# PSUM bank rotation in the attention step, the layout of the transposed softmax weights for the second batch pair, and the order of work on ScalarE and VectorE

A Trainium2 kernel in raw Bass, reviewed for correctness before it was run.

## The reference

~~~python
import numpy as np
import jax
import jax.numpy as jnp
def _softmax(x, axis=-1):
    return jax.nn.softmax(x, axis=axis)
def _gelu(x):
    return jax.nn.gelu(x, approximate=True)
def _silu(x):
    return jax.nn.silu(x)
def _sigmoid(x):
    return jax.nn.sigmoid(x)
def _layernorm(x, axis=-1, eps=1e-05):
    m = jnp.mean(x, axis=axis, keepdims=True)
    v = jnp.var(x, axis=axis, keepdims=True)
    return (x - m) / jnp.sqrt(v + eps)
def _scatter_add(tgt, idx, src, axis=0):
    return tgt.at[idx].add(src)
def _segment_sum(src, seg, n):
    return jax.ops.segment_sum(src, seg, n)
kernel_name = 'mk_xattn_seq_d1_seqx_r8_ae25a0'
def setup_inputs(seed: int=0):
    np.random.seed(seed)
    _w = jnp.asarray
    def _rec_inputs():
        import jax
        import jax.numpy as jnp
        _rk = jax.random.key(seed)
        x = 7.22e-05 + 1 * jax.random.normal(jax.random.fold_in(_rk, 1), (64, 64, 128), jnp.float32)
        _lenS = 64 - jax.random.randint(jax.random.fold_in(_rk, 7), (64,), 0, max(1, 64 // 4) + 1, jnp.int32)
        _lenS2 = 64 - jax.random.randint(jax.random.fold_in(_rk, 8), (64,), 0, max(1, 64 // 4) + 1, jnp.int32)
        _ctx_768P = jax.random.normal(jax.random.fold_in(_rk, 11), (64, 16, 96), jnp.float32)
        _ctx_768c = jax.random.dirichlet(jax.random.fold_in(_rk, 511), 0.3 * jnp.ones((16,), jnp.float32), (64, 64))
        _ctx_768t = jnp.einsum('bsk,bkd->bsd', _ctx_768c, _ctx_768P)
        _ctx_768t = _ctx_768t * jax.lax.rsqrt(jnp.mean(jnp.square(_ctx_768t)) + 1e-12) * 0.953939
        ctx_768 = 0.000651243 + 0.998673 * (_ctx_768t + 0.3 * jax.random.normal(jax.random.fold_in(_rk, 611), (64, 64, 96), jnp.float32))
        return (x, ctx_768)
    x, ctx_768 = _rec_inputs()
    def _L0_xattn_setup():
        import jax, jax.numpy as jnp
        import numpy as np
        HEADS = 16
        D_HEAD = 64
        EPS = 1e-05
        def _ln(x, g, b):
            m = jnp.mean(x, axis=-1, keepdims=True)
            v = jnp.var(x, axis=-1, keepdims=True)
            return (x - m) * jax.lax.rsqrt(v + EPS) * g + b
        def _attn(xq, xc, Wq, Wk, Wv, Wo, bo):
            B, N, _ = xq.shape
            S = xc.shape[1]
            q = (xq @ Wq).reshape(B, N, HEADS, D_HEAD)
            k = (xc @ Wk).reshape(B, S, HEADS, D_HEAD)
            v = (xc @ Wv).reshape(B, S, HEADS, D_HEAD)
            scale = D_HEAD ** (-0.5)
            scores = jnp.einsum('bnhd,bshd->bhns', q, k) * scale
            attn = jax.nn.softmax(scores, axis=-1)
            out = jnp.einsum('bhns,bshd->bnhd', attn, v).reshape(B, N, HEADS * D_HEAD)
            return out @ Wo + bo
        def _geglu_ff(x, Wp, bp, Wf, bf):
            h = x @ Wp + bp
            a, gate = jnp.split(h, 2, axis=-1)
            return a * jax.nn.gelu(gate, approximate=False) @ Wf + bf
        key = jax.random.key(seed)
        ks = jax.random.split(key, 16)
        dim, ctx, inner, ffin = (128, 96, HEADS * D_HEAD, 4 * 128)
        def w(k, i, o):
            return jax.random.normal(k, (i, o), jnp.float32) * i ** (-0.5)
        inp = {'x': jax.random.normal(ks[0], (4, 256, dim), jnp.float32), 'context': jax.random.normal(ks[1], (4, 77, ctx), jnp.float32), 'Wq1': w(ks[2], dim, inner), 'Wk1': w(ks[3], dim, inner), 'Wv1': w(ks[4], dim, inner), 'Wo1': w(ks[5], inner, dim), 'bo1': jnp.zeros((dim,), jnp.float32), 'Wq2': w(ks[6], dim, inner), 'Wk2': w(ks[7], ctx, inner), 'Wv2': w(ks[8], ctx, inner), 'Wo2': w(ks[9], inner, dim), 'bo2': jnp.zeros((dim,), jnp.float32), 'Wp': w(ks[10], dim, 2 * ffin), 'bp': jnp.zeros((2 * ffin,), jnp.float32), 'Wf': w(ks[11], ffin, dim), 'bf': jnp.zeros((dim,), jnp.float32), 'g1': jnp.ones((dim,), jnp.float32), 'b1': jnp.zeros((dim,), jnp.float32), 'g2': jnp.ones((dim,), jnp.float32), 'b2': jnp.zeros((dim,), jnp.float32), 'g3': jnp.ones((dim,), jnp.float32), 'b3': jnp.zeros((dim,), jnp.float32)}
        return inp
    _L0_xattn_all = _L0_xattn_setup()
    _L0_xattn_in = {k: v for k, v in _L0_xattn_all.items() if k in ('Wq1', 'Wk1', 'Wv1', 'Wo1', 'bo1', 'Wq2', 'Wk2', 'Wv2', 'Wo2', 'bo2', 'Wp', 'bp', 'Wf', 'bf', 'g1', 'b1', 'g2', 'b2', 'g3', 'b3')}
    del _L0_xattn_all
    return {'x': x, 'ctx_768': ctx_768, 'L0_xattn_Wq1': _L0_xattn_in['Wq1'], 'L0_xattn_Wk1': _L0_xattn_in['Wk1'], 'L0_xattn_Wv1': _L0_xattn_in['Wv1'], 'L0_xattn_Wo1': _L0_xattn_in['Wo1'], 'L0_xattn_bo1': _L0_xattn_in['bo1'], 'L0_xattn_Wq2': _L0_xattn_in['Wq2'], 'L0_xattn_Wk2': _L0_xattn_in['Wk2'], 'L0_xattn_Wv2': _L0_xattn_in['Wv2'], 'L0_xattn_Wo2': _L0_xattn_in['Wo2'], 'L0_xattn_bo2': _L0_xattn_in['bo2'], 'L0_xattn_Wp': _L0_xattn_in['Wp'], 'L0_xattn_bp': _L0_xattn_in['bp'], 'L0_xattn_Wf': _L0_xattn_in['Wf'], 'L0_xattn_bf': _L0_xattn_in['bf'], 'L0_xattn_g1': _L0_xattn_in['g1'], 'L0_xattn_b1': _L0_xattn_in['b1'], 'L0_xattn_g2': _L0_xattn_in['g2'], 'L0_xattn_b2': _L0_xattn_in['b2'], 'L0_xattn_g3': _L0_xattn_in['g3'], 'L0_xattn_b3': _L0_xattn_in['b3']}
def reference(x, ctx_768, L0_xattn_Wq1, L0_xattn_Wk1, L0_xattn_Wv1, L0_xattn_Wo1, L0_xattn_bo1, L0_xattn_Wq2, L0_xattn_Wk2, L0_xattn_Wv2, L0_xattn_Wo2, L0_xattn_bo2, L0_xattn_Wp, L0_xattn_bp, L0_xattn_Wf, L0_xattn_bf, L0_xattn_g1, L0_xattn_b1, L0_xattn_g2, L0_xattn_b2, L0_xattn_g3, L0_xattn_b3):
    import jax
    import jax.numpy as jnp
    def _L0_xattn_ref(x, context, Wq1, Wk1, Wv1, Wo1, bo1, Wq2, Wk2, Wv2, Wo2, bo2, Wp, bp, Wf, bf, g1, b1, g2, b2, g3, b3):
        import jax, jax.numpy as jnp
        import numpy as np
        HEADS = 16
        D_HEAD = 64
        EPS = 1e-05
        def _ln(x, g, b):
            m = jnp.mean(x, axis=-1, keepdims=True)
            v = jnp.var(x, axis=-1, keepdims=True)
            return (x - m) * jax.lax.rsqrt(v + EPS) * g + b
        def _attn(xq, xc, Wq, Wk, Wv, Wo, bo):
            B, N, _ = xq.shape
            S = xc.shape[1]
            q = (xq @ Wq).reshape(B, N, HEADS, D_HEAD)
            k = (xc @ Wk).reshape(B, S, HEADS, D_HEAD)
            v = (xc @ Wv).reshape(B, S, HEADS, D_HEAD)
            scale = D_HEAD ** (-0.5)
            scores = jnp.einsum('bnhd,bshd->bhns', q, k) * scale
            attn = jax.nn.softmax(scores, axis=-1)
            out = jnp.einsum('bhns,bshd->bnhd', attn, v).reshape(B, N, HEADS * D_HEAD)
            return out @ Wo + bo
        def _geglu_ff(x, Wp, bp, Wf, bf):
            h = x @ Wp + bp
            a, gate = jnp.split(h, 2, axis=-1)
            return a * jax.nn.gelu(gate, approximate=False) @ Wf + bf
        x = _attn(_ln(x, g1, b1), _ln(x, g1, b1), Wq1, Wk1, Wv1, Wo1, bo1) + x
        x = _attn(_ln(x, g2, b2), context, Wq2, Wk2, Wv2, Wo2, bo2) + x
        x = _geglu_ff(_ln(x, g3, b3), Wp, bp, Wf, bf) + x
        return x
    x = _L0_xattn_ref(x, ctx_768, L0_xattn_Wq1, L0_xattn_Wk1, L0_xattn_Wv1, L0_xattn_Wo1, L0_xattn_bo1, L0_xattn_Wq2, L0_xattn_Wk2, L0_xattn_Wv2, L0_xattn_Wo2, L0_xattn_bo2, L0_xattn_Wp, L0_xattn_bp, L0_xattn_Wf, L0_xattn_bf, L0_xattn_g1, L0_xattn_b1, L0_xattn_g2, L0_xattn_b2, L0_xattn_g3, L0_xattn_b3)
    return x
_drawn_inputs = setup_inputs
def setup_inputs(seed=0):
    import zlib
    import numpy as np
    out = dict(_drawn_inputs(seed))
    spreads = {'L0_xattn_bo1': (0.0, 0.1),
     'L0_xattn_bo2': (0.0, 0.1),
     'L0_xattn_bp': (0.0, 0.1),
     'L0_xattn_bf': (0.0, 0.1),
     'L0_xattn_g1': (1.0, 0.2),
     'L0_xattn_b1': (0.0, 0.1),
     'L0_xattn_g2': (1.0, 0.2),
     'L0_xattn_b2': (0.0, 0.355),
     'L0_xattn_g3': (1.0, 0.2),
     'L0_xattn_b3': (0.0, 0.1)}
    factors = {}
    for name, (base, spread) in spreads.items():
        noise = np.random.default_rng([zlib.crc32(name.encode()), seed]).standard_normal(out[name].shape)
        drawn = base * np.exp(spread * noise) if base else spread * noise
        out[name] = jnp.asarray(drawn.astype(out[name].dtype))
    for name, factor in factors.items():
        out[name] = (out[name] * factor).astype(out[name].dtype)
    return out
~~~

## The kernel before

This version passed the check below.

Parts that the change does not touch are left out, as marked.

~~~python
import concourse.bass as bass
from concourse import mybir
from concourse.alu_op_type import AluOpType as ALU
from contextlib import ExitStack
def xattn_block(nc, x, ctx_in, Wq1, Wk1, Wv1, Wo1, bo1, Wq2, Wk2, Wv2, Wo2, bo2, Wp, bp, Wf, bf,
                g1, b1, g2, b2, g3, b3, out):
    f32 = mybir.dt.float32
    f32r = mybir.dt.float32r
    ACT = mybir.ActivationFunctionType
    AX = mybir.AxisListType
    B, N, D = x.shape
    DC = ctx_in.shape[2]
    INNER = Wq1.shape[1]
    DH = 64
    H = INNER // DH
    HP = H // 2
    FF = Wf.shape[0]
    GB = 4
    PP = GB // 2
    GT = GB * N
    NG = B // GB
    NPAIR = B // 2
    SCALE = DH ** -0.5
    EPS = 1e-5
    HALF = H // 2 * N
    TF = H * GT // 512
    NCH = FF // 128
    PARTS = ((0, 0), (1, 0), (0, 1))
    DK = (D, DC)
    A2, FFK = NG, 2 * NG
    OUT_SPLIT = (range(8), range(8, 11), range(11, H))
    stack = ExitStack()
    with stack:
        def sb(name, shape, dt=f32):
            return stack.enter_context(nc.sbuf_tensor(name, shape, dt))
        def sem(name):
            return stack.enter_context(nc.semaphore(name))
        xs = sb("xs", [128, NPAIR, D])
        ident = sb("ident", [128, 128])
        AW = [[sb(f"AW{a}{s}", [128, H, D], f32r) for s in "hl"] for a in range(2)]
        OW = [[sb(f"OW{a}{s}", [128, H, D], f32r) for s in "hl"] for a in range(2)]
# ... lines 42 to 71 left out
        with ExitStack() as region:
            def rb(name, shape, dt=f32):
                return region.enter_context(nc.sbuf_tensor(name, shape, dt))
# ... lines 75 to 85 left out
        with ExitStack() as region:
            T = [rb(f"T{s}", [128, GB, H, N], f32r) for s in "hl"]
            U = [rb(f"U{s}", [128, H, GT], f32r) for s in "hl"]
# ... lines 89 to 94 left out
        ps_s = [stack.enter_context(nc.psum_tensor(f"ps_s{i}", [128, 512], f32)) for i in range(2)]
        ring = [stack.enter_context(nc.psum_tensor(f"ring{i}", [128, 512], f32)) for i in range(5)]
        ps_m = stack.enter_context(nc.psum_tensor("ps_m", [128, 512], f32))
# ... lines 98 to 159 left out
        def pairs(K):
            return xs[:, bass.ds(PP * K, PP), :]
        def phase(K, a):
            return K // NG if isinstance(K, int) else a
        def steps(eng, step, before_last=None):
# ... lines 165 to 178 left out
        def known(J):
            return J if isinstance(J, int) else NG // 2
        def prep_plan(a):
            first = (0, 1, 8, 9)
            return ([("T", 4 * q, wT[a][w]) for w in range(3) for q in range(2)]
                    + [("A", n, AW[a]) for n in first] + [("O", n, OW[a]) for n in first])
        def DKW(a, i):
            return (DK[a], D, DK[a])[i // 2]
        def first_t_bank(K, i):
            return ring[(10 + i if K == 0 else 36 + i) % 5]
        t_bank = (ring[1], ring[2], ring[3], ring[4], ring[0], ps_s[0], ps_s[1], ps_m)
        def pt_bank(K, p, q):
            if p == 0:
                return ring[q]
            return ring[1 + q] if known(K) == FFK - 1 else ps_s[q]
        def prep_bank(m):
            return ring[(m if m < 10 else 8 + m) % 5]
        def u_bank(p, c):
            return ring[((2 if p == 0 else 16) + c) % 5]
        def u_src(p, c, a):
            return u_bank(p, c)[0:DK[a], :].rearrange("d (h n) -> d h n", n=N)
        def u_dst(s, p, c, a):
            t = 128 * p + 64 * (c // 2)
            return U[s][0:DK[a], c % 2:H:2, t:t + N]
        block = stack.enter_context(nc.Block())
        @block.sync
        def _(sp):
            xv = x.rearrange("(t b) n d -> (b n) t d", b=2)
            ov = out.rearrange("(t b) n d -> (b n) t d", b=2)
            def load_w(a, w, src):
                if w == 3:
                    sp.dma_start(wo_st[a][:, :, :], src.rearrange("(h p) d -> p h d", p=128)).then_inc(w_in[a][w], 16)
                else:
                    sp.dma_start(wst[a][w][0:src.shape[0], :], src).then_inc(w_in[a][w], 16)
            def load_x(g):
                sp.dma_start(xs[:, PP * g:PP * g + PP, :], xv[:, PP * g:PP * g + PP, :]).then_inc(x_in[g], 16)
# ... lines 215 to 234 left out
            sp.dma_start(bp_col[:, :], bp.rearrange("(c p) -> p c", p=128),
                         allow_slow_non_contiguous=True).then_inc(c_in, 16)
            sp.dma_start(wp_raw[:, :], Wp).then_inc(ff_in, 16)
            sp.dma_start(wf_raw[:, :, :], Wf.rearrange("(c p) d -> p c d", p=128)).then_inc(ff_in, 16)
            def load_context(k, buf, first):
                if not first:
                    sp.wait_ge(kd_ready, 8 * (k + A2 - 1))
                    sp.wait_ge(xt_fill, k + A2 - 1)
                src = ctx_in[bass.ds(GB * k, GB), :, :].rearrange("b s d -> s b d")
                for r in (0, 64):
                    sp.dma_start(cx[buf][r:r + 64, :, :], src).then_inc(cx_in[buf], 16)
            load_context(0, 0, True)
            load_context(1, 1, True)
# ... lines 248 to 250 left out
            def store(f):
                sp.wait_ge(fin_add, f + FFK + 1)
                sp.dma_start(ov[:, bass.ds(PP * f, PP), :], xs[:, bass.ds(PP * f, PP), :]).then_inc(out_st, 16)
            with sp.Fori(0, NG) as f:
# ... lines 255 to 257 left out
        def _(pool):
# ... lines 259 to 274 left out
            def gain_offset(K, ln, first=False):
                pool.wait_ge(ln_z, 2 * K + 2)
                gb = gam[:, ln:ln + 1, :].broadcast_to([128, PP, D])
                bb = bet[:, ln:ln + 1, :].broadcast_to([128, PP, D])
# ... lines 279 to 285 left out
            def key_hi(K, ln):
                pool.tensor_tensor(kn[:, :, :].bitcast(f32r), xg[:, :, :],
                                   bet[:, ln:ln + 1, :].broadcast_to([128, PP, D]), ALU.add).then_inc(kn_hi, 1)
            def key_copies(K, buf, a, first=False):
                if not first and known(K) > 1:
                    pool.wait_ge(u_fill, 8 * K - 8)
                if a == 0:
                    pool.wait_ge(kn_hi, K + 1)
# ... lines 294 to 296 left out
                    for b in range(2):
                        rows = slice(64 * b, 64 * b + 64)
                        off = bet[rows, 0:1, :].broadcast_to([64, PP, D])
                        for r in (0, 64):
# ... lines 301 to 303 left out
                            pool.tensor_tensor(lo[r:r + 64, :, b, :], xn[rows, :, :], kn[rows, :, :],
                                               ALU.subtract).then_inc(kd_ready, 1)
                            pool.wait_ge(kd_ready, 8 * K + (n + 2))
                            n += 2
                else:
                    k = K - A2
                    pool.wait_ge(cx_in[buf], 16 * (k - buf) + 32)
                    pool.tensor_tensor(kd[buf][0][:, :, 0:DC], cx[buf][:, :, :],
                                       one[:, :].unsqueeze(2).broadcast_to([128, GB, DC]), ALU.mult).then_inc(kd_hi, 1)
                    pool.wait_ge(kd_hi, k + 1)
                    pool.tensor_tensor(kd[buf][1][:, :, 0:DC], cx[buf][:, :, :],
                                       kd[buf][0][:, :, 0:DC].bitcast(f32), ALU.subtract).then_inc(kd_ready, 8)
            def normalise(K, p, buf=0):
                pool.wait_ge(rs_done, 2 * K + p + 1)
                v = (P1[buf] if p else P0)[:, :].rearrange("r (h s) -> r h s", h=H)
                pool.tensor_tensor(v, v, rs[:, p, :].unsqueeze(2).broadcast_to([128, H, N]), ALU.mult).then_inc(p_norm, 1)
            def centre_scale(K, a):
# ... lines 321 to 323 left out
                pool.tensor_tensor(xz[:, :, :], v, mv[:, :, 0:1].broadcast_to([128, PP, D]),
                                   ALU.subtract).then_inc(ln_c, 1)
                pool.wait_ge(ln_c, K - 1)
                pool.tensor_tensor(xz[:, :, :], xz[:, :, :], rstd[:, :].unsqueeze(2).broadcast_to([128, PP, D]),
                                   ALU.mult).then_inc(ln_z, 2)
            def fold_sums(K, buf):
                pool.wait_ge(exp_1, 2 * K + 2)
                if known(K) > 0:
# ... lines 332 to 365 left out
            def ff_weights():
                pool.wait_ge(ffw_hi, 2)
                pool.tensor_tensor(wp[1][:, :], wp_raw[:, :], wp[0][:, :].bitcast(f32),
                                   ALU.subtract).then_inc(ffw_lo, 1)
                pool.tensor_tensor(wf[1][:, :, :], wf_raw[:, :, :], wf[0][:, :, :].bitcast(f32),
                                   ALU.subtract).then_inc(ffw_lo, 1)
            steps(pool, step)
            gain_offset(34, 2)
            inverse_std(35)
            def y_rest(f, par):
                pool.wait_ge(y_hi, 2 * f + 2)
                h = slice(NCH // 2, NCH)
                pool.tensor_tensor(yh[par][1][:, h, :], yf[par][:, h, :], yh[par][0][:, h, :].bitcast(f32),
                                   ALU.subtract).then_inc(y_lo_2, 1)
            def ff_step(f, par, apply=True, stat=True):
                if apply:
                    gain_offset(f + (FFK + 3), 2)
# ... lines 383 to 392 left out
        def _(act):
            def prepare(a, banks):
                plan = prep_plan(a)
                for i in banks:
# ... lines 397 to 400 left out
                    if kind == "T":
                        act.activation(dst[:, n:n + 2, 0:DKW(a, i)],
                                       bank[:, 0:2 * DKW(a, i)].rearrange("p (h d) -> p h d", h=2),
                                       ACT.Copy).then_inc(prep_a, 1)
                    else:
                        act.activation(dst[0][0:DK[a], n:n + 7:2, :],
                                       bank[0:DK[a], :].rearrange("p (h d) -> p h d", h=4),
                                       ACT.Copy).then_inc(prep_a, 1)
            def xt_half(K, par, a, bank, first=False):
                act.wait_ge(xt_fill, K + 1)
                if not first:
                    act.wait_ge(s_fill, 4 * K - 4)
                act.activation(batches(xt[par][0]), bank[:, 0:GT].rearrange("d (p q c) -> d p q c", q=2, c=64),
                               ACT.Copy).then_inc(xt_hi, 1)
                if a == 1:
                    act.wait_ge(t_fill, 8 * K)
                    act.activation(ct[0][0:DC, :], bank[0:DC, GT:2 * GT], ACT.Copy).then_inc(ct_hi, 1)
            def t_half(K, a, first=False):
                for i in range(TF):
                    act.wait_ge(t_fill, 8 * K + (i + 1))
                    if not first and i == 0:
                        act.wait_ge(s_fill, 4 * K)
                    bank = first_t_bank(K, i) if first else t_bank[i]
                    act.activation(T[0][:, :, 2 * i:2 * i + 2, :].rearrange("d b h s -> d h b s"),
                                   bank[:, :].rearrange("d (h b s) -> d h b s", h=2, b=GB),
                                   ACT.Copy).then_inc(t_hi, 1)
            def exps_0(K, first=False):
                for h in range(H):
                    if h % HP == 0:
                        act.wait_ge(nmx_done, 2 * K + (h // HP + 1))
                    if h == 0 and not first:
                        act.wait_ge(pt_fill, 4 * K - 2)
                        act.wait_ge(rs_done, 2 * K - 1)
                    act.activation(P0[:, N * h:N * h + N], ps_s[h // HP][:, N * (h % HP):N * (h % HP) + N],
                                   ACT.Exp, bias=nmx[:, h:h + 1], scale=SCALE,
                                   accum_out=sm[:, 0, h:h + 1]).then_inc(exp_0, 1)
            def exps_1(K, buf, halves=(0, 1)):
                for h in halves:
                    act.wait_ge(s_sub, 2 * K + (h + 1))
                    v = P1[buf][:, HALF * h:HALF * h + HALF]
                    act.activation(v, v, ACT.Exp, scale=SCALE).then_inc(exp_1, 1)
            def pt_half(K, p, first=False):
                for q in range(2):
                    act.wait_ge(pt_fill, 4 * K + (2 * p + q + 1))
                    if q == 0 and not (first and p == 0):
                        act.wait_ge(u_fill, 8 * K + 4 * p)
                    src = pt_bank(K, p, q)[:, :].rearrange("r (h c) -> r h c", h=4)
                    for e, r in ((0, 0), (1, 64)):
                        act.activation(pt[r:r + 64, 4 * q:4 * q + 4, e, :], src[r:r + 64, :, :],
                                       ACT.Copy).then_inc(pt_hi, 1)
            def u_half(K, p, a, first=False):
                for c in range(4):
                    act.wait_ge(u_fill, 8 * K + (4 * p + c + 1))
                    if c == 0 and p == 0 and not first:
                        act.wait_ge(o_fill, K)
                    act.activation(u_dst(0, p, c, a), u_src(p, c, a), ACT.Copy).then_inc(u_hi, 1)
            def out_copy(K, a, src):
                act.wait_ge(o_fill, K + 1)
                if not (isinstance(K, int) and K == 0):
                    act.wait_ge(fin_fill, K)
                act.activation(oT[:, :], src, ACT.Identity, bias=bo_col[:, a:a + 1]).then_inc(o_out, 1)
            def step(J, par, a):
                pt_half(J, 0, known(J) == 0)
                if known(J) < 31:
                    exps_0(J + 1)
                    exps_1(J + 1, 1 - par, (0,))
                xt_half(J + 2, par, phase(J + 2, a), ps_s[0])
                if known(J) > 0:
                    out_copy(J - 1, phase(J - 1, a), ps_m[:, 0:GT])
                u_half(J, 0, phase(J, a), known(J) == 0)
                pt_half(J, 1)
                if known(J) < 31:
                    exps_1(J + 1, 1 - par, (1,))
                if known(J) < 30:
                    t_half(J + 2, phase(J + 2, a))
                u_half(J, 1, phase(J, a))
            prepare(0, range(10))
            act.wait_ge(consts, 7)
            xt_half(0, 0, 0, ps_m, True)
            t_half(0, 0, 1)
            xt_half(1, 1, 0, ps_m, True)
            prepare(0, range(10, 14))
            act.wait_ge(c_in, 128)
            exps_0(0, True)
            prepare(1, range(6))
            exps_1(0, 0)
            prepare(1, range(6, 14))
            t_half(1, 0, 2)
            def ff_weights():
                act.wait_ge(ff_in, 32)
                act.wait_ge(s_fill, 4 * FFK)
                act.activation(wp[0][:, :], wp_raw[:, :], ACT.Copy).then_inc(ffw_hi, 1)
                act.activation(wf[0][:, :, :], wf_raw[:, :, :], ACT.Copy).then_inc(ffw_hi, 1)
            steps(act, step, ff_weights)
            def ff_xt(K, par):
                act.wait_ge(xt_fill, K + 1)
                act.activation(batches(xt[par][0]), ring[2][:, 0:GT].rearrange("d (p q c) -> d p q c", q=2, c=64),
                               ACT.Copy).then_inc(xt_hi, 1)
            def gelus(f, first=False):
                for c in range(NCH):
# ... lines 501 to 505 left out
            def y_half(f, par):
                for i in range(2):
                    act.wait_ge(y_done, 4 * f + (2 * i + 2))
                    if i == 0:
                        act.wait_ge(o_fill, f + (FFK - 1))
                    h = slice(2 * i, 2 * i + 2)
                    act.activation(yh[par][0][:, h, :], yf[par][:, h, :], ACT.Copy).then_inc(y_hi, 1)
            def ff_step(f, par, first=False, turn=True, up=True):
                if up:
                    gelus(f, first)
# ... lines 516 to 532 left out
        def _(dve):
# ... lines 534 to 550 left out
            def xrow(K, a, p):
                return xs[:, bass.ds(PP * (K - a * NG) + p, 1), :].rearrange("r o d -> r (o d)")
            def norm_stats(K, a, first=False):
                if a > 0:
                    dve.wait_ge(fin_add, K - (NG - 1))
                for p in range(PP):
                    dve.bn_stats(stats[:, p, :], xrow(K, a, p)).then_inc(st_done, 1)
# ... lines 558 to 560 left out
            def norm_apply(K, a, first=False):
# ... lines 562 to 564 left out
                for p in range(PP):
                    dve.tensor_scalar(xz[:, p, :], xrow(K, a, p), mv[:, p, 0:1], rstd[:, p:p + 1],
                                      ALU.subtract, ALU.mult).then_inc(ln_z, 1)
            def xt_rest(K, par, a, src):
                dve.wait_ge(xt_hi, K + 1)
                if a == 1:
                    dve.wait_ge(ct_hi, K - (A2 - 1))
                dve.tensor_tensor(batches(xt[par][1]), src[:, 0:GT].rearrange("d (p q c) -> d p q c", q=2, c=64),
                                  batches(xt[par][0]).bitcast(f32),
                                  ALU.subtract).then_inc(xt_lo, 1)
                if a == 1:
                    dve.tensor_tensor(ct[1][0:DC, :], src[0:DC, GT:2 * GT], ct[0][0:DC, :].bitcast(f32),
                                      ALU.subtract).then_inc(ct_lo, 1)
            def t_rest(K, first=0):
                for i in range(TF):
                    dve.wait_ge(t_hi, 8 * K + (i + 1))
                    bank = first_t_bank(K, i) if first else t_bank[i]
                    dst = [t[:, :, 2 * i:2 * i + 2, :].rearrange("d b h s -> d h b s") for t in T]
                    dve.tensor_tensor(dst[1], bank[:, :].rearrange("d (h b s) -> d h b s", h=2, b=GB),
                                      dst[0].bitcast(f32), ALU.subtract).then_inc(t_lo, 1)
            def maxes_0(K, first=False):
                for h in range(2):
                    dve.wait_ge(s_fill, 4 * K + (h + 1))
                    m = mx[:, 0, HP * h:HP * h + HP]
                    dve.tensor_reduce(m, ps_s[h][:, :].rearrange("r (h s) -> r h s", s=N), AX.X,
                                      ALU.max).then_inc(mx_done, 1)
                    dve.wait_ge(mx_done, 4 * K + (h + 1))
                    dve.tensor_scalar(nmx[:, HP * h:HP * h + HP], m, -SCALE, None, ALU.mult).then_inc(nmx_done, 1)
            def maxes_1(K, buf):
                for h in range(2):
                    dve.wait_ge(s_fill, 4 * K + (h + 3))
# ... lines 596 to 598 left out
                    dve.wait_ge(mx_done, 4 * K + (h + 3))
                    dve.tensor_tensor(P1[buf][:, HALF * h:HALF * h + HALF].rearrange("r (h s) -> r h s", s=N), v,
                                      m.unsqueeze(2).broadcast_to([128, HP, N]), ALU.subtract).then_inc(s_sub, 1)
            def inverse_0(K):
                dve.wait_ge(exp_0, H * K + H)
                dve.reciprocal(rs[:, 0, :], sm[:, 0, :]).then_inc(rs_done, 1)
            def sums_1(K):
                dve.wait_ge(fold_done, 3 * K + 3)
                dve.tensor_reduce(sm[:, 1, :], fold[2][:, :, :], AX.X, ALU.add).then_inc(sum_done, 1)
                dve.wait_ge(sum_done, K + 1)
                dve.reciprocal(rs[:, 1, :], sm[:, 1, :]).then_inc(rs_done, 1)
            def pt_rest(K, p):
                for q in range(2):
                    src = pt_bank(K, p, q)[:, :].rearrange("r (h c) -> r h c", h=4)
                    for e, r in ((0, 0), (1, 64)):
                        dve.wait_ge(pt_hi, 8 * K + (4 * p + 2 * q + e + 1))
                        dve.tensor_tensor(pt[64 - r:128 - r, 4 * q:4 * q + 4, e, :], src[r:r + 64, :, :],
                                          pt[r:r + 64, 4 * q:4 * q + 4, e, :].bitcast(f32),
                                          ALU.subtract).then_inc(pt_lo, 1)
            def u_rest(K, p, a, banks=range(4)):
                for c in banks:
                    dve.wait_ge(u_hi, 8 * K + (4 * p + c + 1))
                    dve.tensor_tensor(u_dst(1, p, c, a), u_src(p, c, a), u_dst(0, p, c, a).bitcast(f32),
                                      ALU.subtract).then_inc(u_lo, 1)
            def fin(K, a, src):
                dve.wait_ge(fin_fill, K + 1)
                v = pairs(K - a * NG)
                dve.tensor_tensor(v, src[:, 0:GT].rearrange("r (p d) -> r p d", p=PP), v, ALU.add)\
                    .then_inc(fin_add, 1)
            def step(J, par, a):
                if known(J) < 31:
                    maxes_0(J + 1)
                if known(J) > 0:
                    sums_1(J)
                pt_rest(J, 0)
                norm_stats(J + 3, phase(J + 3, a))
                if known(J) < 31:
                    maxes_1(J + 1, 1 - par)
                xt_rest(J + 2, par, phase(J + 2, a), ps_s[0])
                dve.wait_ge(st_done, 2 * J + 8)
                dve.wait_ge(ln_z, 2 * J + 6)
                if known(J) < 31:
                    inverse_0(J + 1)
                norm_aggregate(J + 3)
                u_rest(J, 0, phase(J, a), range(2))
                if known(J) > 0:
                    fin(J - 1, phase(J - 1, a), ps_m)
                u_rest(J, 0, phase(J, a), range(2, 4))
                pt_rest(J, 1)
                if known(J) < 30:
                    t_rest(J + 2)
                u_rest(J, 1, phase(J, a))
            def norm_first(g):
                dve.wait_ge(x_in[g], 16)
# ... lines 653 to 690 left out
            def y_rest(f, par):
                dve.wait_ge(y_hi, 2 * f + 1)
                h = slice(0, NCH // 2)
                dve.tensor_tensor(yh[par][1][:, h, :], yf[par][:, h, :], yh[par][0][:, h, :].bitcast(f32),
                                  ALU.subtract).then_inc(y_lo, 1)
            def ff_step(f, par, first=False, second=False, up=True, turn=True, apply=True, stat=True, rest=True):
                if not first and rest:
                    y_rest(f - 1, 1 - par)
# ... lines 699 to 702 left out
                if stat:
                    norm_stats(f + (FFK + 4), 2)
                    dve.wait_ge(st_done, 2 * f + (2 * FFK + 10))
                if turn:
                    xt_rest(f + (FFK + 2), par, 2, ring[2])
# ... lines 708 to 725 left out
        def _(pe):
            def prepare(a, banks):
                plan = prep_plan(a)
                for i in banks:
                    kind, n, dst = plan[i]
                    m = 14 * a + i
                    if 10 <= m < 15:
                        pe.wait_ge(t_lo, m - 6)
                    elif m >= 5:
                        pe.wait_ge(prep_v, m - 4)
# ... lines 736 to 744 left out
                    else:
# ... lines 746 to 752 left out
                        for j in range(4):
                            hp, r = (n + 2 * j) // 2, 64 * (n % 2)
                            last = pe.matmul(bank[0:DK[a], 128 * j:128 * j + 128], left[r:r + 64, hp, 0:DK[a]],
                                             right[r:r + 64, hp, :], start=True, stop=True)
                    last.then_inc(prep_fill, 1)
            def turn(K, par, a, bank, first=False):
                if a == 1:
                    k = K - A2
                    pe.wait_ge(cx_in[par], 16 * (k - par) + 32)
                pe.wait_ge(xn_ready, K + 1)
                if first:
                    if K > 0:
                        pe.wait_ge(xt_lo, K)
                elif known(K) == FFK + 1:
                    pe.wait_ge(xt_lo, K)
                else:
                    pe.wait_ge(s_sub, 2 * K - 1)
                for p in range(PP):
                    last = pe.transpose(bank[:, 128 * p:128 * p + 128], xn[:, p, :], ident[:, :])
                if a == 1:
                    for b in range(GB):
                        last = pe.transpose(bank[0:DC, GT + N * b:GT + N * b + N], cx[par][0:64, b, :],
                                            ident[0:64, 0:64])
                last.then_inc(xt_fill, 1)
            def t_products(K, par, a, first=0):
                pe.wait_ge(xt_lo, K + 1)
                if a == 1:
                    pe.wait_ge(ct_lo, K - (A2 - 1))
                mov = [batches(t) for t in xt[par]] if a == 0 else [t[0:DC, :] for t in ct]
                for i in range(TF):
                    if first:
                        bank = first_t_bank(K, i)
                        if i >= 5:
                            pe.wait_ge(t_lo, 8 * K + i - 4)
                        else:
                            pe.wait_ge(prep_v, (6 if K == 0 else 24) + i)
                    else:
                        bank = t_bank[i]
                        if 1 <= i < 5:
                            pe.wait_ge(u_lo, 8 * (K - 2) + i)
                        elif i in (5, 6):
                            pe.wait_ge(pt_lo, 8 * (K - 2) + (2 * i - 4))
                        elif i == 7 and known(K) > 2:
                            pe.wait_ge(fin_add, K - 2)
                    for j in range(2):
                        o = bank[:, GT * j:GT * j + GT]
                        for n, (s, m) in enumerate(PARTS):
                            last = pe.matmul(o, AW[a][s][0:DK[a], 2 * i + j, :], mov[m],
                                             start=(n == 0), stop=(n == 2))
                    last.then_inc(t_fill, 1)
            def scores(K, p, par, first=False, halves=(0, 1)):
                if p == 0:
                    pe.wait_ge(t_lo, 8 * K + 8)
                for h in halves:
                    if p == 1:
                        pe.wait_ge(exp_0, H * K + HP * (h + 1))
                    elif not first:
                        pe.wait_ge(s_sub, 2 * K + (h - 1))
                    n = 0
                    for b in range(2):
                        for s, m in PARTS:
                            last = pe.matmul(ps_s[h][:, :], xt[par][s][:, p, 128 * b:128 * b + 128],
                                             T[m][:, 2 * p + b, 8 * h:8 * h + 8, :].rearrange("d h s -> d (h s)"),
                                             start=(n == 0), stop=(n == 5))
                            n += 1
                    last.then_inc(s_fill, 1)
            def turn_softmax(K, p, buf=0, with_t=True, turned=0):
                pe.wait_ge(p_norm, 2 * K + (p + 1))
                if p == 0 and with_t:
                    pe.wait_ge(t_lo, 8 * K + 13)
                for q in range(2):
                    if p == 1:
                        if known(K) == FFK - 1:
                            pe.wait_ge(u_lo, 8 * K + 1)
                        elif q == 0:
                            pe.wait_ge(xt_lo, K + 3)
                            if turned == 1:
                                pe.wait_ge(ct_lo, K - (A2 - 3))
                        else:
                            pe.wait_ge(s_sub, 2 * K + 4)
                    if p == 0 and q == 1:
                        if known(K) > 0:
                            pe.wait_ge(u_lo, 8 * K - 3)
                        else:
                            pe.wait_ge(t_lo, 8 * K + 14)
                    for j in range(4):
                        hp = 4 * q + j
                        last = pe.transpose(pt_bank(K, p, q)[:, 128 * j:128 * j + 128],
                                            (P1[buf] if p else P0)[:, 128 * hp:128 * hp + 128], ident[:, :])
                    last.then_inc(pt_fill, 1)
            def u_products(K, p, par, a, with_t=True, banks=range(4)):
                pe.wait_ge(pt_lo, 8 * K + (4 * p + 4))
                pe.wait_ge(kd_ready, 8 * K + 8)
                for c in banks:
                    b, e = c // 2, c % 2
                    r = 64 * e
                    if p == 1:
                        if with_t:
                            pe.wait_ge(t_lo, 8 * (K + 2) + (c + 1))
                        elif c == 0:
                            pe.wait_ge(u_lo, 8 * K + 4)
                    o = u_src(p, c, a).rearrange("d h n -> d (h n)")
                    pe.matmul(o, kd[par][0][:, 2 * p + b, 0:DK[a]], pt[:, :, e, 64 * b:64 * b + 64],
                              start=True, stop=False)
                    last = pe.matmul(o, kd[par][1][r:r + 64, 2 * p + b, 0:DK[a]],
                                     pt[r:r + 64, :, e, 64 * b:64 * b + 64], start=False, stop=True)
                    last.then_inc(u_fill, 1)
            def out_products(K, a, heads=range(H)):
                if heads[0] == 0:
                    pe.wait_ge(u_lo, 8 * K + 8)
                n = 3 * heads[0]
                for h in heads:
                    for s, m in PARTS:
                        last = pe.matmul(ps_m[:, 0:GT], OW[a][s][0:DK[a], h, :], U[m][0:DK[a], h, :],
                                         start=(n == 0), stop=(n == 3 * H - 1))
                        n += 1
                if heads[-1] == H - 1:
                    last.then_inc(o_fill, 1)
            def turn_back(K, bank):
                pe.wait_ge(o_out, K + 1)
                for p in range(PP):
                    last = pe.transpose(bank[:, 128 * p:128 * p + 128], oT[:, 128 * p:128 * p + 128], ident[:, :])
                last.then_inc(fin_fill, 1)
            def step(J, par, a):
                turn_softmax(J, 0, with_t=known(J) < 31)
                if known(J) < 31:
                    scores(J + 1, 0, 1 - par)
                for heads in OUT_SPLIT:
                    if known(J) > 0:
                        out_products(J - 1, phase(J - 1, a), heads)
                    if known(J) < 31 and heads[-1] < H - 1:
                        scores(J + 1, 1, 1 - par, halves=(0,) if heads[0] == 0 else (1,))
                    if heads == OUT_SPLIT[1]:
                        turn(J + 2, par, phase(J + 2, a), ps_s[0])
                u_products(J, 0, par, phase(J, a), banks=range(2))
                if known(J) > 0:
                    turn_back(J - 1, ps_m)
                u_products(J, 0, par, phase(J, a), banks=range(2, 4))
                turn_softmax(J, 1, par, turned=phase(J + 2, a))
                if known(J) < 30:
                    t_products(J + 2, par, phase(J + 2, a))
                if known(J) == 31:
                    up_products(0, 0, range(NCH), True)
                u_products(J, 1, par, phase(J, a), known(J) < 30)
            def up_products(f, par, chunks=range(2 * NCH), first=False):
                K = f + FFK
                if first:
                    pe.wait_ge(ffw_lo, 2)
                pe.wait_ge(xt_lo, K + 1)
                mov = [batches(t) for t in xt[par]]
                for c in chunks:
                    gate = c < NCH
                    i, j = (c % NCH) // 2, c % 2
                    if j == 0:
                        if gate and first:
                            if i == 0:
                                pe.wait_ge(xt_lo, K + 2)
                            else:
                                pe.wait_ge(s_sub, 2 * FFK)
                        elif first:
                            pe.wait_ge(u_lo, 8 * FFK - 4 + i)
                        elif gate:
                            pe.wait_ge(gel_done, 4 * f - (2 - 2 * i))
# ... lines 916 to 921 left out
                    if j == 1:
                        last.then_inc(gate_fill if gate else a_fill, 1)
            def down_products(f, par):
                K = f + FFK
# ... lines 926 to 929 left out
                for c in range(NCH):
                    for s, m in PARTS:
                        last = pe.matmul(ring[3][:, 0:GT], wf[s][:, c, :], yh[par][m][:, c, :],
                                         start=(n == 0), stop=(n == 3 * NCH - 1))
                        n += 1
                last.then_inc(o_fill, 1)
            def ff_turn(K, first=False):
                pe.wait_ge(xn_ready, K + 1)
                if first:
                    pe.wait_ge(u_lo, 8 * FFK - 2)
                else:
                    pe.wait_ge(xt_lo, K)
                for p in range(PP):
                    last = pe.transpose(ring[2][:, 128 * p:128 * p + 128], xn[:, p, :], ident[:, :])
                last.then_inc(xt_fill, 1)
            def ff_step(f, par, up=True, turn=True, down=True):
                if up:
# ... lines 947 to 949 left out
                K = f + (FFK - 2)
                pe.wait_ge(fin_add, K)
                turn_back(K, ring[4])
                if down:
# ... lines 954 to 981 left out
_INS = ["x", "ctx_768"] + [f"L0_xattn_{n}" for n in
        ("Wq1", "Wk1", "Wv1", "Wo1", "bo1", "Wq2", "Wk2", "Wv2", "Wo2", "bo2", "Wp", "bp", "Wf", "bf",
         "g1", "b1", "g2", "b2", "g3", "b3")]
def kernel(**inputs):
# ... lines 986 to 991 left out
    for name in _INS:
        a = _np.ascontiguousarray(inputs[name])
        arrays[f"in_{name}"] = a
        args.append(nc.dram_tensor(f"in_{name}", a.shape, _mybir.dt.from_np(a.dtype), kind="ExternalInput").ap())
    o = nc.dram_tensor("out", arrays["in_x"].shape, _mybir.dt.from_np(arrays["in_x"].dtype),
# ... lines 997 to 1001 left out
~~~

## The change

All T products, transposed softmax tiles and value products of an attention step now rotate through the five `ring` banks in one fixed cycle of twenty uses. `ps_s` is left to the scores and the `xn` turn, and `ps_m` to the output projection. For the second batch pair, the high part of the transposed weights fills slot 0 of `pt` on all 128 partitions and the low part fills slot 1, so one copy and one subtraction replace two of each. The value products then run as 64-row matmuls that alternate between the two halves of the array. On ScalarE the second exponential half moves ahead of the second transposed copy, and on VectorE the next statistics move behind the turn's low part.

~~~diff
--- before.py
+++ after.py
@@ -184,14 +184,9 @@
                     + [("A", n, AW[a]) for n in first] + [("O", n, OW[a]) for n in first])
         def DKW(a, i):
             return (DK[a], D, DK[a])[i // 2]
         def first_t_bank(K, i):
-            return ring[(10 + i if K == 0 else 36 + i) % 5]
-        t_bank = (ring[1], ring[2], ring[3], ring[4], ring[0], ps_s[0], ps_s[1], ps_m)
-        def pt_bank(K, p, q):
-            if p == 0:
-                return ring[q]
-            return ring[1 + q] if known(K) == FFK - 1 else ps_s[q]
+            return (10 + i if K == 0 else 36 + i) % 5
         def prep_bank(m):
             return ring[(m if m < 10 else 8 + m) % 5]
         def u_bank(p, c):
             return ring[((2 if p == 0 else 16) + c) % 5]
@@ -419,11 +414,11 @@
                 for i in range(TF):
                     act.wait_ge(t_fill, 8 * K + (i + 1))
                     if not first and i == 0:
                         act.wait_ge(s_fill, 4 * K)
-                    bank = first_t_bank(K, i) if first else t_bank[i]
+                    bank = first_t_bank(K, i) if first == 1 or first == 2 else (8 + i) % 5
                     act.activation(T[0][:, :, 2 * i:2 * i + 2, :].rearrange("d b h s -> d h b s"),
-                                   bank[:, :].rearrange("d (h b s) -> d h b s", h=2, b=GB),
+                                   ring[bank][:, :].rearrange("d (h b s) -> d h b s", h=2, b=GB),
                                    ACT.Copy).then_inc(t_hi, 1)
             def exps_0(K, first=False):
                 for h in range(H):
                     if h % HP == 0:
@@ -443,9 +438,12 @@
                 for q in range(2):
                     act.wait_ge(pt_fill, 4 * K + (2 * p + q + 1))
                     if q == 0 and not (first and p == 0):
                         act.wait_ge(u_fill, 8 * K + 4 * p)
-                    src = pt_bank(K, p, q)[:, :].rearrange("r (h c) -> r h c", h=4)
+                    src = ring[(6 * p + q) % 5][:, :].rearrange("r (h c) -> r h c", h=4)
+                    if p == 1:
+                        act.activation(pt[:, 4 * q:4 * q + 4, 0, :], src, ACT.Copy).then_inc(pt_hi, 1)
+                        continue
                     for e, r in ((0, 0), (1, 64)):
                         act.activation(pt[r:r + 64, 4 * q:4 * q + 4, e, :], src[r:r + 64, :, :],
                                        ACT.Copy).then_inc(pt_hi, 1)
             def u_half(K, p, a, first=False):
@@ -467,11 +465,11 @@
                 xt_half(J + 2, par, phase(J + 2, a), ps_s[0])
                 if known(J) > 0:
                     out_copy(J - 1, phase(J - 1, a), ps_m[:, 0:GT])
                 u_half(J, 0, phase(J, a), known(J) == 0)
-                pt_half(J, 1)
                 if known(J) < 31:
                     exps_1(J + 1, 1 - par, (1,))
+                pt_half(J, 1)
                 if known(J) < 30:
                     t_half(J + 2, phase(J + 2, a))
                 u_half(J, 1, phase(J, a))
             prepare(0, range(10))
@@ -577,11 +575,11 @@
                                       ALU.subtract).then_inc(ct_lo, 1)
             def t_rest(K, first=0):
                 for i in range(TF):
                     dve.wait_ge(t_hi, 8 * K + (i + 1))
-                    bank = first_t_bank(K, i) if first else t_bank[i]
+                    bank = first_t_bank(K, i) if first else (8 + i) % 5
                     dst = [t[:, :, 2 * i:2 * i + 2, :].rearrange("d b h s -> d h b s") for t in T]
-                    dve.tensor_tensor(dst[1], bank[:, :].rearrange("d (h b s) -> d h b s", h=2, b=GB),
+                    dve.tensor_tensor(dst[1], ring[bank][:, :].rearrange("d (h b s) -> d h b s", h=2, b=GB),
                                       dst[0].bitcast(f32), ALU.subtract).then_inc(t_lo, 1)
             def maxes_0(K, first=False):
                 for h in range(2):
                     dve.wait_ge(s_fill, 4 * K + (h + 1))
@@ -608,11 +606,16 @@
                 dve.wait_ge(sum_done, K + 1)
                 dve.reciprocal(rs[:, 1, :], sm[:, 1, :]).then_inc(rs_done, 1)
             def pt_rest(K, p):
                 for q in range(2):
-                    src = pt_bank(K, p, q)[:, :].rearrange("r (h c) -> r h c", h=4)
+                    src = ring[(6 * p + q) % 5][:, :].rearrange("r (h c) -> r h c", h=4)
+                    if p == 1:
+                        dve.wait_ge(pt_hi, 6 * K + (q + 5))
+                        dve.tensor_tensor(pt[:, 4 * q:4 * q + 4, 1, :], src,
+                                          pt[:, 4 * q:4 * q + 4, 0, :].bitcast(f32), ALU.subtract).then_inc(pt_lo, 1)
+                        continue
                     for e, r in ((0, 0), (1, 64)):
-                        dve.wait_ge(pt_hi, 8 * K + (4 * p + 2 * q + e + 1))
+                        dve.wait_ge(pt_hi, 6 * K + (2 * q + e + 1))
                         dve.tensor_tensor(pt[64 - r:128 - r, 4 * q:4 * q + 4, e, :], src[r:r + 64, :, :],
                                           pt[r:r + 64, 4 * q:4 * q + 4, e, :].bitcast(f32),
                                           ALU.subtract).then_inc(pt_lo, 1)
             def u_rest(K, p, a, banks=range(4)):
@@ -630,14 +633,14 @@
                     maxes_0(J + 1)
                 if known(J) > 0:
                     sums_1(J)
                 pt_rest(J, 0)
-                norm_stats(J + 3, phase(J + 3, a))
                 if known(J) < 31:
                     maxes_1(J + 1, 1 - par)
                 xt_rest(J + 2, par, phase(J + 2, a), ps_s[0])
+                dve.wait_ge(ln_z, 2 * J + 6)
+                norm_stats(J + 3, phase(J + 3, a))
                 dve.wait_ge(st_done, 2 * J + 8)
-                dve.wait_ge(ln_z, 2 * J + 6)
                 if known(J) < 31:
                     inverse_0(J + 1)
                 norm_aggregate(J + 3)
                 u_rest(J, 0, phase(J, a), range(2))
@@ -786,17 +789,17 @@
                             pe.wait_ge(t_lo, 8 * K + i - 4)
                         else:
                             pe.wait_ge(prep_v, (6 if K == 0 else 24) + i)
                     else:
-                        bank = t_bank[i]
-                        if 1 <= i < 5:
-                            pe.wait_ge(u_lo, 8 * (K - 2) + i)
-                        elif i in (5, 6):
-                            pe.wait_ge(pt_lo, 8 * (K - 2) + (2 * i - 4))
-                        elif i == 7 and known(K) > 2:
-                            pe.wait_ge(fin_add, K - 2)
+                        bank = (8 + i) % 5
+                        if i < 3:
+                            pe.wait_ge(u_lo, 8 * (K - 2) + (i + 2))
+                        elif i < 5:
+                            pe.wait_ge(pt_lo, 6 * (K - 2) + (i + 2))
+                        else:
+                            pe.wait_ge(t_lo, 8 * K + (i - 4))
                     for j in range(2):
-                        o = bank[:, GT * j:GT * j + GT]
+                        o = ring[bank][:, GT * j:GT * j + GT]
                         for n, (s, m) in enumerate(PARTS):
                             last = pe.matmul(o, AW[a][s][0:DK[a], 2 * i + j, :], mov[m],
                                              start=(n == 0), stop=(n == 2))
                     last.then_inc(t_fill, 1)
@@ -815,49 +818,48 @@
                                              T[m][:, 2 * p + b, 8 * h:8 * h + 8, :].rearrange("d h s -> d (h s)"),
                                              start=(n == 0), stop=(n == 5))
                             n += 1
                     last.then_inc(s_fill, 1)
-            def turn_softmax(K, p, buf=0, with_t=True, turned=0):
+            def turn_softmax(K, p, buf=0, with_t=True):
                 pe.wait_ge(p_norm, 2 * K + (p + 1))
                 if p == 0 and with_t:
-                    pe.wait_ge(t_lo, 8 * K + 13)
+                    pe.wait_ge(t_lo, 8 * K + 16)
                 for q in range(2):
-                    if p == 1:
-                        if known(K) == FFK - 1:
-                            pe.wait_ge(u_lo, 8 * K + 1)
-                        elif q == 0:
-                            pe.wait_ge(xt_lo, K + 3)
-                            if turned == 1:
-                                pe.wait_ge(ct_lo, K - (A2 - 3))
-                        else:
-                            pe.wait_ge(s_sub, 2 * K + 4)
-                    if p == 0 and q == 1:
-                        if known(K) > 0:
-                            pe.wait_ge(u_lo, 8 * K - 3)
-                        else:
-                            pe.wait_ge(t_lo, 8 * K + 14)
+                    if p == 1 and q == 1:
+                        pe.wait_ge(u_lo, 8 * K + 1)
+                    if p == 0 and q == 1 and known(K) > 0:
+                        pe.wait_ge(u_lo, 8 * K - 3)
                     for j in range(4):
                         hp = 4 * q + j
-                        last = pe.transpose(pt_bank(K, p, q)[:, 128 * j:128 * j + 128],
+                        last = pe.transpose(ring[(6 * p + q) % 5][:, 128 * j:128 * j + 128],
                                             (P1[buf] if p else P0)[:, 128 * hp:128 * hp + 128], ident[:, :])
                     last.then_inc(pt_fill, 1)
             def u_products(K, p, par, a, with_t=True, banks=range(4)):
-                pe.wait_ge(pt_lo, 8 * K + (4 * p + 4))
+                pe.wait_ge(pt_lo, 6 * K + (2 * p + 4))
                 pe.wait_ge(kd_ready, 8 * K + 8)
                 for c in banks:
-                    b, e = c // 2, c % 2
-                    r = 64 * e
                     if p == 1:
                         if with_t:
-                            pe.wait_ge(t_lo, 8 * (K + 2) + (c + 1))
+                            pe.wait_ge(t_lo, 8 * (K + 2) + (c + 4))
                         elif c == 0:
                             pe.wait_ge(u_lo, 8 * K + 4)
-                    o = u_src(p, c, a).rearrange("d h n -> d (h n)")
-                    pe.matmul(o, kd[par][0][:, 2 * p + b, 0:DK[a]], pt[:, :, e, 64 * b:64 * b + 64],
-                              start=True, stop=False)
-                    last = pe.matmul(o, kd[par][1][r:r + 64, 2 * p + b, 0:DK[a]],
-                                     pt[r:r + 64, :, e, 64 * b:64 * b + 64], start=False, stop=True)
-                    last.then_inc(u_fill, 1)
+                    if c % 2 == 0:
+                        continue
+                    b = c // 2
+                    o = [u_src(p, c - 1 + e, a).rearrange("d h n -> d (h n)") for e in range(2)]
+                    lo_hi = [(kd[par][1][64 * e:64 * e + 64, 2 * p + b, 0:DK[a]],
+                              pt[64 * e:64 * e + 64, :, e if p == 0 else 0, 64 * b:64 * b + 64]) for e in range(2)]
+                    if p == 0:
+                        for e in range(2):
+                            pe.matmul(o[e], kd[par][0][:, 2 * p + b, 0:DK[a]], pt[:, :, e, 64 * b:64 * b + 64],
+                                      start=True, stop=False)
+                    else:
+                        for m in range(2):
+                            for e in range(2):
+                                pe.matmul(o[e], kd[par][0][64 * e:64 * e + 64, 2 * p + b, 0:DK[a]],
+                                          pt[64 * e:64 * e + 64, :, m, 64 * b:64 * b + 64], start=(m == 0), stop=False)
+                    for e in range(2):
+                        pe.matmul(o[e], *lo_hi[e], start=False, stop=True).then_inc(u_fill, 1)
             def out_products(K, a, heads=range(H)):
                 if heads[0] == 0:
                     pe.wait_ge(u_lo, 8 * K + 8)
                 n = 3 * heads[0]
@@ -887,9 +889,9 @@
                 u_products(J, 0, par, phase(J, a), banks=range(2))
                 if known(J) > 0:
                     turn_back(J - 1, ps_m)
                 u_products(J, 0, par, phase(J, a), banks=range(2, 4))
-                turn_softmax(J, 1, par, turned=phase(J + 2, a))
+                turn_softmax(J, 1, par)
                 if known(J) < 30:
                     t_products(J + 2, par, phase(J + 2, a))
                 if known(J) == 31:
                     up_products(0, 0, range(NCH), True)
~~~

## The check

The check is the build for the chip, then a run in the instruction-level simulator with its race detector on. The run must end, and the outputs must be finite and agree with the reference within bounds. The ways it can end:

A. it passes
B. a data race: two accesses to the same memory (SBUF, PSUM or DRAM) that nothing orders, a PSUM bank conflict among them
C. a semaphore race: a wait that different increments can meet, or an increment or clear that is not ordered with a wait and can change what the wait sees
D. deadlock or hang: instructions wait on each other for ever, whether the build finds the cycle, the simulator stops, or the run times out
E. NaN or inf turns up in an output or on the way
F. wrong values: finite, but they differ from the reference by more than the check allows
G. a read of memory that was never written or still holds another tile's data, or an access out of bounds
H. the build refuses the kernel: no space, an operand or instruction that the hardware rules do not allow, or a check of the builder such as low-precision accumulation
I. the chip stops the program with an error

## The review, before the run

**Ring banks (most risk).** The order in step J is:
- pt0: banks 0, 1
- u0: banks 2, 3, 4, 0
- pt1: banks 1, 2
- t(J+2): banks 3, 4, 0, 1, 2, 3, 4, 0
- u1: banks 1, 2, 3, 4

That is twenty uses, so each fill must wait for the reader five uses back.
- pt0 q0 follows t i7 of J+1. `pe.wait_ge(t_lo, 8 * K + 16)` is exact.
- pt0 q1 follows u1 c0, and `u_lo, 8 * K - 3` is exact. At J=0, t_lo 16 covers every preamble bank.
- u0 c0–c2 follow u1 c1–c3 of J-1. `out_products(J-1)` has already waited u_lo 8J. c3 follows pt0 q0, covered by pt_lo 6K+4.
- pt1 q0 follows pt0 q1, already awaited by u0. pt1 q1 follows u0 c0, `u_lo, 8 * K + 1`.
- t i0–i2 wait u_lo 8J+2..4 for u0 c1–c3. i3 and i4 wait pt_lo 6J+5 and 6J+6 for pt1. i5–i7 wait t_lo 8K+1..3. All are exact.
- u1 c0–c3 follow t i3–i6, t_lo +4..+7. The waits for c-1 and c both run before the pair's matmuls, because `continue` comes after the wait.

**Tail.** Steps 30 and 31 have no t. u1 takes banks 1, 2 after pt1 (pt_lo 6K+6) and banks 3, 4 after u0 (u_lo 8K+4). Bank 0 at J=31 follows u0 c3 of step 30, covered by that same wait. For J=30, t_lo 256 equals 8·32, so it is reachable. The feed-forward waits (u_lo 252+i, 254) match step 31's bank use, which is unchanged.

**ps_s.** The next scores wait s_sub, plus `t_lo, 8 * K + 8`, which follows the xt consumption. `turn` waits s_sub 2K-1, or xt_lo at K=33. The removed waits protected only the old uses.

**ps_m.** The `fin_add` wait in `t_products` is gone. The next `out_products` waits u_lo 8K+8, and VectorE issues `fin` before those `u_rest` calls. The old step 31 already relied on this ordering.

**Counts.** pt_hi and pt_lo are now 4+2 = 6 per step. The waits are 6K+1..4 and 6K+5..6 on VectorE, and 6K+4, 6K+5 and 6K+6 on PE. No visible wait keeps the old 8K form.

**pt reuse.** ScalarE waits `u_fill, 8 * K + 4 * p` before writing the high part. VectorE's write follows pt_hi, so the PE has finished reading both slots. All partitions and both slots are rewritten for p=1.

**Products.** For p=1, kd_hi meets the high and low parts, then kd_lo meets the high part in slot 0. For p=0 the high part is at slot e, partitions 64e. `kd` holds copies on both halves. Operand partitions match, and 64-row f32r matmuls were already in use. The two halves write different banks, so the collision the Trainium skill's PSUM page describes for row tiles sharing one bank cannot occur. Each bank gets one start.

**Deadlock.** `exps_1(J+1, …, (1,))` needs s_sub 2J+4. That comes from scores the PE issues before u0, so `pt_half(J, 1)` is not starved. `ln_z, 2 * J + 6` is already implied by `xt_rest(J+2)`, since `gain_offset(J+2)` waited for that value. `mv` is still guarded before `norm_aggregate`.

**Preamble.** `first_t_bank` now returns an index, and all three visible users index `ring` with it. `False` falls through to the rotation.

**Numerics.** The same three partial products are summed in fp32. Shapes are [64, 8, 64], 512 columns, within one bank.

**Least trust:** the `ps_m` reuse that rests on VectorE program order, and any omitted line that might still use the old pt counts.

A 87%, B 4%, C 1%, D 3%, E 0.5%, F 2%, G 0.5%, H 1.5%, I 0.5%

Forecast: A

## The result

The version passed the check.

## Why

The run shows only that this version passed, as the version before it did. No run with a part left out is shown, so every slip below is counted from the code and marked "not run".

**One cycle of twenty ring uses.** In a middle step the PE fills banks in this order: pt0 0, 1; u0 2, 3, 4, 0; pt1 1, 2; t 3, 4, 0, 1, 2, 3, 4, 0; u1 1, 2, 3, 4. Twenty is a multiple of five, so every fill takes the bank used five fills earlier, also across a step boundary. Each new wait, or one already passed on the PE, names the VectorE read of that earlier use.
- `pe.wait_ge(t_lo, 8 * K + 16)` covers the last T product, which leaves bank 0 to pt0.
- With the old `8 * K + 13`, three reads would have been unnamed. In a middle step the PE has already waited `+7` of that T set in u1, so there only the read of i = 7 would have been open, a race on bank 0 (not run).
- `pe.wait_ge(t_lo, 8 * (K + 2) + (c + 4))` covers i = 3 to 6, which hold banks 1 to 4. The old `c + 1` would have let u1 write bank 1 while i = 3 was still being read (not run).

**Six `pt` increments per step.** ScalarE and VectorE each make four for p = 0 and two for p = 1. The waits agree: `6 * K + (2 * q + e + 1)`, `6 * K + (q + 5)`, `pe.wait_ge(pt_lo, 6 * (K - 2) + (i + 2))`, and `pe.wait_ge(pt_lo, 6 * K + (2 * p + 4))`, which gives 6K+4 and 6K+6.

Suppose the last had stayed at `8 * K + (4 * p + 4)`. In PE order, `u_products(0, 1)` stands before `turn_softmax(1, 0)`. The former would wait for pt_lo 8, but only 6 exist by then. The next ones come from `pt_rest(1, 0)`, which needs the latter's transposes, so the kernel would deadlock in step 0 (not run).

**The paired products.** The `continue` for even c stands after the wait block. In steps 30 and 31 the wait `pe.wait_ge(u_lo, 8 * K + 4)` is made only at c == 0. A `continue` above it would have dropped the explicit guard on banks 3 and 4, leaving them to VectorE's program order behind the wait on `pt_lo` (not run).

**Layout of `pt` for p = 1.** Slot 0 holds the high part on all 128 partitions and slot 1 the low part. The loop over m multiplies the high keys by both, and `e if p == 0 else 0` takes the high weights for the low keys. With plain `e`, the odd heads would have multiplied the low keys by the low weights, losing one correction term (not run). Whether the check's bounds would notice that is not settled.

**`ps_s` and `ps_m`.** No T product or softmax turn uses these banks now. `ps_s` is guarded by the `exp_0` and `s_sub` waits, by `xt_lo` for the last turn, and by `pe.wait_ge(t_lo, 8 * K + 8)`, which follows the reads of the turn.

`ps_m` lost its explicit `fin_add` wait in `t_products`. It rests on VectorE issuing `fin(J - 1, …)` before `u_rest(J, 1, …)`, whose count `out_products` awaits. The version before had no such wait in step 30 either, and passed.

**Moved work.** `exps_1` half 1 waits for `s_sub` 2J+4, from scores that the PE issues before u0 and a subtraction that VectorE issues before `u_rest(J, 0, …)`, so placing it before `pt_half(J, 1)` closes no cycle.

The evidence does not settle how much slack any wait has, nor whether the step became faster.

## On a chip

By the Trainium skill's PSUM page, two row tiles writing one bank and quadrant at the same time raise a collision error or, for very narrow outputs, give silently wrong sums. The code puts the two 64-row streams in different banks, and the simulator pass does not show their real overlap on silicon. The reuse of `ps_m` also rests on an earlier VectorE read being over when a later instruction's increment arrives; no chip run is shown.

## The review in hindsight

The forecast of A was right. The deciding step was to write out the twenty uses of a step, state that "each fill must wait for the reader five uses back", and compare every wait with that reader. It did the same for the steps without T products, where "t_lo 256 equals 8·32, so it is reachable" closed the hang suspicion, and it recounted the waits for the new `pt` period of six on VectorE and the PE.

It also noticed that the waits for both members of a pair run before the pair's matmuls, because `continue` comes after the wait, which matters most for the wait at c == 0 in the last two steps.

Naming the `ps_m` reuse as the least trusted place was fair. The change removed that guard while the bank kept being reused, and what remains is program order on another engine. The review tied it to the earlier version, whose last step already relied on the same order. No real flaw stands out.

## What to carry to other kernels

When buffers move into one rotation, list the uses of a whole trip, check that their number is a multiple of the buffer count, and match each fill's wait to every reader one rotation back. Repeat this for the first and last trips, where some uses drop out. When a change alters how often a semaphore rises per trip, recompute every wait on it on every engine. Where an explicit wait is removed, name the wait or program order that still covers the buffer.
